# A change to a kernel

A Trainium2 kernel in raw Bass. Each change is traced through the code before it is run; then its result is given, and at the end why.

## The inputs

From the reference program:

~~~python
kernel_name = 'mk_gnn_resnorm_d2_gnn_r16_7bb477'
~~~

The reference program's inputs, by name, type and shape:

~~~text
x: float32 [625, 512]
src: int32 [10000]
dst: int32 [10000]
edge_attr_128: float32 [10000, 128]
edge_type_2: int32 [10000]
L0_gnn_W1: float32 [512, 640]
L0_gnn_b1: float32 [512]
L0_gnn_W2: float32 [512, 512]
L0_gnn_b2: float32 [512]
L0_gnn_W_ih: float32 [1536, 512]
L0_gnn_W_hh: float32 [1536, 512]
L0_gnn_b_ih: float32 [1536]
L0_gnn_b_hh: float32 [1536]
L0_gnn_gamma: float32 [512]
L0_gnn_beta: float32 [512]
L0_gnn_run_mean: float32 [512]
L0_gnn_run_var: float32 [512]
L1_gnn_basis1: float32 [30, 512, 512]
L1_gnn_att1: float32 [2, 30]
L1_gnn_gate_w1: float32 [2, 512, 1]
L1_gnn_root1: float32 [512, 512]
L1_gnn_bias1: float32 [512]
L1_gnn_basis2: float32 [30, 512, 512]
L1_gnn_att2: float32 [2, 30]
L1_gnn_gate_w2: float32 [2, 512, 1]
L1_gnn_root2: float32 [512, 512]
L1_gnn_bias2: float32 [512]
~~~

## The kernel

This version passes the check below. Parts that the changes do not touch are left out, as marked.

~~~python
from contextlib import ExitStack
import numpy as np
import concourse.bass as bass
from concourse import mybir
from concourse.alu_op_type import AluOpType as ALU
ACT = mybir.ActivationFunctionType
AX = mybir.AxisListType
F32 = mybir.dt.float32
F32R = mybir.dt.float32r
F16 = mybir.dt.float16
BF16 = mybir.dt.bfloat16
I32 = mybir.dt.int32
P = 128
N = 625
NT = 5
NP = NT * P
E = 10000
ET = 80
H = 512
KT = H // P
ED = 128
BASES = 30
REL = 2
UNIT = 4
UNITS = ET // UNIT
BEFORE = NT + UNITS + 1
EA_BANKS = (5, 7, 6, 6)
EARLY = 3
WIN = 32
WINS = NP // WIN
FOLD = P // WIN
# ... lines 32 to 40 left out
BLK = 8
OVER = BASES - GROUP
ROWS = 8
CONSTS = 4
WT = H // (BLK * ROWS)
HALF = NP // 2
RN = REL * NP
EXACT = 4096
PACK = 8
GPACK = 128
BN_EPS = 1e-5
LN_EPS = 1e-5
# ... lines 53 to 93 stand in the diff
class Jobs:
    def __init__(self):
        self.list = plan_jobs()
        self.at = {name: n for n, (name, _) in enumerate(self.list)}
        self.drains = {}
        count = {"A": 0, "V": 0}
# ... lines 100 to 106 stand in the diff
def gnn_kernel(nc, t):
    jobs = Jobs()
    ctx = ExitStack()
    with ctx:
        def sb(name, shape, dt=F32):
            return ctx.enter_context(nc.sbuf_tensor(name, shape, dt))
        def sem(name):
            return ctx.enter_context(nc.semaphore(name))
# ... lines 115 to 121 stand in the diff
        CT_r = sb("CT_r", [P, NT, RN], F32R)
        basis = sb("basis", [P, SLOTS, QTR, 2, H])
        with nc.sbuf_tensor("R", [P, NT * H], F32) as R:
            pass
        xT_lo = sb("xT_lo", [P, KT, NP], F32R)
        with nc.sbuf_tensor("RT", [P, KT, NP], F32) as RT:
            pass
        xT_hi = sb("xT_hi", [P, KT, NP], F32R)
# ... lines 130 to 136 stand in the diff
        with (nc.sbuf_tensor("x_kept", [P, 4608], F32),
              nc.sbuf_tensor("rhi", [P, 2, UNIT, H], F32R) as rhi,
              nc.sbuf_tensor("rlo", [P, 2, UNIT, H], F32R) as rlo,
              nc.sbuf_tensor("oh", [P, 2, UNIT, P], F32R) as oh):
            pass
# ... lines 142 to 155 stand in the diff
        etyp = sb("etyp", [P, ET], I32)
        dstf = sb("dstf", [P, ET])
# ... lines 158 to 172 left out
        sprow = sb("sprow", [1, 2, ET])
        uspan = sb("uspan", [1, 3, UNITS])
# ... lines 175 to 193 stand in the diff
        spread = x1[0:GROUP, 2, 2 * P:3 * P]
        sel = sb("sel", [P, 2, 4, 32])
        gate = sb("gate", [P, 2, 2 * NT])
# ... lines 197 to 200 left out
        ps = ctx.enter_context(nc.psum_tensor("ps", [P, 8, 512], F32))
# ... lines 202 to 211 left out
        win_cnt = X[:, 14304:14304 + WINS]
        fold = X[:, 14160:14160 + WIN]
# ... lines 214 to 223 stand in the diff
        span_in = sem("span_in")
        const_in = sem("const_in")
# ... lines 226 to 228 left out
        x_in = sem("x_in")
        w1b_in = sem("w1b_in")
        rows_in = sem("rows_in")
# ... lines 232 to 238 stand in the diff
        root_in = sem("root_in")
        root_hi_ready = sem("root_hi_ready")
        root_ready = sem("root_ready")
        gate_in = [sem("gate_in0"), sem("gate_in1")]
        gate_sums = sem("gate_sums")
        gates_ready = sem("gates_ready")
        w_hi_in = sem("w_hi_in")
# ... lines 246 to 249 left out
        dve_step = sem("dve_step")
# ... lines 251 to 261 left out
        fold_ready = sem("fold_ready")
# ... lines 263 to 275 left out
        lo_ready = sem("lo_ready")
        oh_ready = sem("oh_ready")
        next_ready = sem("next_ready")
        next_free = sem("next_free")
        sums_done = sem("sums_done")
        r_acc = sem("r_acc")
        var_ready = sem("var_ready")
        std_ready = sem("std_ready")
        r_drained = sem("r_drained")
        bank_full = sem("bank_full")
        drained = {"A": sem("act_drained"), "V": sem("dve_drained")}
        basis_used = sem("basis_used")
        n_ready = sem("n_ready")
        x1_sum = sem("x1_sum")
        sd_ready = sem("sd_ready")
        x1_ready = sem("x1_ready")
        early_full = sem("early_full")
        early_drained = sem("early_drained")
        upper_ready = sem("upper_ready")
        flag_ready = sem("flag_ready")
        ct_rounded = sem("ct_rounded")
        out_ready = sem("out_ready")
        def drained_by(eng, name):
            e, n = jobs.drains[name]
            eng.wait_ge(drained[e], n)
        def full(eng, name):
            eng.wait_ge(bank_full, jobs.at[name] + 1)
# ... lines 303 to 329 left out
        def _(sp):
# ... lines 331 to 334 left out
            for a, b in ((halves[:], t["halves"]), (bias_raw, t["bias"]), (picks_raw, t["picks"])):
                sp.dma_start(a, b).then_inc(bias_in, 16)
            for group in range(2):
                one_each = t["att"].rearrange("(b c) l r -> b c (l r)", c=QTR)
                sp.dma_start(att_rows[:, group], one_each[group * OVER:group * OVER + GROUP, 0]
                             ).then_inc(att_in, 16)
# ... lines 341 to 347 stand in the diff
                    sp.dma_start(gate_rows[layer][r], src.broadcast_to([P, KT, P])).then_inc(gate_in[layer], 16)
            def store_sources(n):
                sp.wait_ge(u_drained, n + 1)
                sp.dma_start(t["u"][n * P:(n + 1) * P, :], u_sb[:, n]).then_inc(u_out, 16)
# ... lines 352 to 372 left out
            sp.wait_ge(early_full, EARLY)
            for half in range(SLOTS):
                rows_of_half = basis_rows(0, EARLY, half).rearrange("p (g n) -> p g n", g=4)
                slot = basis[:, half].rearrange("p g s o -> p g (s o)")
# ... lines 377 to 386 stand in the diff
                    _, layer, tile = name
                    for _ in range(2):
# ... lines 389 to 401 stand in the diff
                if name == ("out", 0, NT - 1):
                    full(sp, name)
                    sp.dma_start(W2T[:], t["root"][1]).then_inc(root_in, 16)
            for n in range(NT):
                sp.wait_ge(out_ready, n + 1)
                sp.dma_start(t["out"][n * P:(n + 1) * P, :], h1[:, n]).then_inc(y_out, 16)
# ... lines 408 to 410 left out
        def _(pool):
# ... lines 412 to 419 left out
            def load_w(layer, r, part, into, done):
                src = t["w"][layer].rearrange("w (g r k c s) h o -> r k c h (w g) s o", g=4, r=REL, k=KT, c=2)
# ... lines 422 to 433 stand in the diff
            for r in (1, 0):
                load_w(1, r, 0, w_hi, w_hi_in)
                load_w(1, r, 1, w_lo, w_lo_in[r])
        @block.scalar
        def _(act):
# ... lines 439 to 453 left out
            for w in range(WINS):
# ... lines 455 to 462 left out
                if w == 2:
                    act.wait_ge(att_ready, 1)
                    for layer in range(2):
                        for r in range(REL):
                            for group in range(2):
                                for s in range(2):
                                    last = nc.scalar.activation(
# ... lines 470 to 475 stand in the diff
                        nc.scalar.copy(early_ev[i][:, 0], ps[:, 3 + i % 2]).then_inc(upper_ready, 1)
                    if w == min(EARLY_AT[i] + 4, WINS - 1):
                        act.wait_ge(early_drained, i + 1)
                        act.dma_start(t["w"][0][i], early_ev[i][:].bitcast(F32)).then_inc(w_out, 16)
            for u in range(UNITS):
                act.wait_ge(sums_done, u + 1)
# ... lines 482 to 487 stand in the diff
                nc.scalar.copy(R_v[:, n], ps[:, n]).then_inc(r_drained, 1)
            def deviation(turn):
# ... lines 490 to 516 stand in the diff
                        for n in range(NT):
# ... lines 518 to 544 stand in the diff
                    nc.scalar.activation(gate[:, 1, 2 * m:2 * m + 2], gate[:, 1, 2 * m:2 * m + 2],
                                         ACT.Sigmoid).then_inc(gates_ready, 1)
                if name in (("M", 0, 1, 0), ("M", 1, NT - 1, 1)):
                    act.wait_ge(root_in, 16 * (name[1] + 1))
# ... lines 549 to 557 stand in the diff
        def _(dve):
            steps = [0]
            def step(ins):
                steps[0] += 1
                ins.then_inc(dve_step, 1)
                dve.wait_ge(dve_step, steps[0])
# ... lines 564 to 630 left out
            for w in range(WINS):
# ... lines 632 to 642 left out
                if w == 1:
                    dve.wait_ge(span_row, 1)
                    dve.tensor_reduce(maskc[:], ident[:].rearrange("p (b c) -> p c b", c=BLK), AX.X, ALU.add)
# ... lines 646 to 651 stand in the diff
                                                   in1=bias_raw, op0=ALU.mult, op1=ALU.add).then_inc(bias_ready, 1)
                for i in range(EARLY):
# ... lines 654 to 687 left out
            def unit(u, bounds):
# ... lines 689 to 696 left out
                with dve.If(end > first + 1):
                    with dve.Fori(first + 1, end) as j:
                        dve.wait_ge(next_free, j + before + (UNITS - u + 1))
                        one_hots(oh_next[:], u, j).then_inc(next_ready, 1)
                if u < UNITS - 1:
                    add_rows(u + 1, range(UNIT - 1))
# ... lines 703 to 713 stand in the diff
                dve.bn_aggr(mv[:, 0], stat[:, 0]).then_inc(x1_sum, 1)
                dve.wait_ge(sd_ready, turn + 1)
# ... lines 716 to 741 stand in the diff
                dve.nop().then_inc(gate_sums, 1)
            for name, e in jobs.list:
                kind = name[0]
                bank = ps[:, jobs.bank(name)]
# ... lines 746 to 770 stand in the diff
                    elif kind == "xT":
                        cols = slice(name[2] * P, (name[2] + 1) * P)
                        dve.wait_ge(upper_ready, jobs.upper[name])
                        ins = dve.tensor_tensor(xT_lo[:, :, cols], bank.rearrange("p (k n) -> p k n", k=KT),
                                                xT_hi[:, :, cols].bitcast(F32), ALU.subtract)
# ... lines 776 to 782 stand in the diff
                if kind == "out" and name[1] == 0:
                    drained_by(dve, name)
                    gate_products(1, name[2])
                if name in (("M", 0, 1, 0), ("M", 1, NT - 1, 1)):
                    dve.wait_ge(root_hi_ready, name[1] + 1)
# ... lines 788 to 805 stand in the diff
        @block.tensor
        def _(pe):
            pe.nop().then_inc(ea_done, 2 * UNIT)
            pe.nop().then_inc(sums_done, 2)
            pe.nop().then_inc(extra_free, GPACK + 1)
            pe.nop().then_inc(next_free, BEFORE + 1)
# ... lines 812 to 842 left out
            def compose(bank, layer, tile, groups=(0, 1)):
                for group in groups:
                    c = 2 * (layer * WT + tile) + group
                    pe.wait_ge(basis_in[c % SLOTS], 16 * (c // SLOTS + 1 + 3 * (c >= SLOTS * EARLY)))
                    for s2 in range(2):
                        s = 2 * group + s2
                        for g in range(4):
                            mm = pe.matmul(bank[32 * g:32 * g + 32], sel[:, layer, s],
                                           basis[:, c % SLOTS, g, s2], start=(s == 0), stop=(s == 3),
                                           tile_position=(0, 32 * g))
                    if group == 0:
                        mm.then_inc(basis_used, 1)
                return mm
# ... lines 856 to 946 left out
            bounds = windows(pe, UNITS - 1)
# ... lines 948 to 955 stand in the diff
                    mm = pe.matmul(bank, a[:, k, m * P:(m + 1) * P], w[:, k], start=(start and i == 0),
                                   stop=(stop and i == len(terms) - 1))
                return mm
            for n, (name, _) in enumerate(jobs.list):
# ... lines 960 to 963 left out
                if n >= 8:
                    drained_by(pe, jobs.list[n - 8][0])
                if name == ("M", 0, 0, 0):
                    pe.wait_ge(flag_ready, 1)
                    many = pe.value_load(flag[0:1, 0:1], min_val=0, max_val=1)
                if kind == "RT":
                    pe.wait_ge(r_drained, name[1] + 1)
# ... lines 971 to 1013 stand in the diff
                elif kind == "xT":
                    _, layer, m = name
                    if layer == 0:
                        pe.wait_ge(x1_ready, m + 1)
# ... lines 1018 to 1030 left out
                elif kind == "out":
# ... lines 1032 to 1037 left out
                    def sources(counts, dt):
                        for q in range(NT * REL):
                            n, r = q // REL, q % REL
                            if m == 0:
                                drained_by(pe, ("M", layer, n, r))
# ... lines 1043 to 1049 stand in the diff
                    with pe.If(many > 0):
                        sources(CT, F32)
                    continue
                mm.then_inc(bank_full, 1)
# ... lines 1054 to 1066 left out
    for part in range(3):
# ... lines 1068 to 1074 left out
        "picks": np.stack([np.ones((P, P), f32), np.tile((np.arange(P)[:, None] % 4 > 1).astype(f32), (1, P))], axis=1),
# ... lines 1076 to 1082 left out
        "xT": k_tiles(x.T),
# ... lines 1084 to 1086 left out
        "W2T": k_tiles(a["L0_gnn_W2"].T),
        "WihT": k_tiles(a["L0_gnn_W_ih"].T),
        "WhhT": k_tiles(a["L0_gnn_W_hh"].T),
# ... lines 1090 to 1102 left out
        "iota": np.tile(np.arange(RN, dtype=np.float16), (P, 1)),
# ... lines 1104 to 1107 left out
    ins = {f"in_{k}": np.ascontiguousarray(v) for k, v in arrays.items()}
# ... lines 1109 to 1121 left out
~~~

## The check

Each version is built for the chip and then run in the instruction-level simulator with its race detector on. The run must end, and the outputs must be finite and agree with the reference within bounds. A version can fail by a data race, a semaphore race, a deadlock, NaN or inf, wrong values, a read of memory that it has not written, or a refusal by the build. The simulator fills memory that was never written with NaN and refuses most reads of bytes that still belong to an earlier tile. The race detector takes semaphore waits and drains, with what follows from them, as order. Queue order serves between TensorE's matmuls and transposes, except in the row-tile case below; on another engine it does not order a compute instruction's write after an earlier compute instruction's read, whatever the distance. It also counts as data races, when nothing orders them, two engines on one PSUM bank and 32-partition quadrant, reads included; two matmuls from different row tiles of one tiling mode into one bank and quadrant; and two Pool instructions in which different Q7 cores both read or both write the same 16 partitions, the cores being counted from each operand's start partition. A wait on an engine's compute instruction covers its earlier compute instructions. Most reads of SBUF or PSUM bytes last written under another tensor's name are refused, padding included.

## Change 1, to the kernel above

~~~diff
--- before.py
+++ after.py
@@ -53,41 +53,49 @@
 W_AFTER_M = ((1, 1), (1, 4), (0, 3))
 SLOTS = 2
 GATHERS = 2 * UNIT
+PARTS = (("WihT", 0), ("WhhT", 0), ("WhhT", 2), ("WihT", 2), ("WihT", 1), ("WhhT", 1))
 def plan_jobs():
-    jobs = [(("RT", n), "AV"[n % 2]) for n in range(NT)]
-    jobs += [(("cnt", 0), "V"), (("cnt", 1), "V")]
-    jobs += [(("agg", o, h), "AV"[h]) for o in range(KT) for h in range(2)]
-    composed = [(("w", layer, tile), "V") for layer in range(2) for tile in range(WT)]
-    for _ in range(EARLY):
-        composed.pop(0)
-    jobs.insert(0, composed.pop(0))
+    composed = [("w", layer, tile) for layer in range(2) for tile in range(WT)][EARLY:]
+    jobs = []
+    def compose():
+        if composed:
+            jobs.append((composed.pop(0), "V"))
+    compose()
+    jobs += [(("RT", n), "V") for n in range(NT)]
+    jobs += [(("agg", o, h), "V") for o in range(KT) for h in range(2)]
+    compose()
     for n in range(NT):
         jobs.append((("r", n), "A"))
-        if n < NT - 1:
-            jobs.append(composed.pop(0))
+        if n in (1, 3):
+            compose()
+    for n in range(NT):
+        jobs.append((("hn", n), "V"))
+        if n == 0:
+            compose()
+    for n in range(NT):
+        jobs.append((("in", n), "V"))
+        if n in (0, 3):
+            compose()
+    for n in range(NT):
         jobs.append((("z", n), "A"))
-        if n == NT - 1:
-            jobs.append(composed.pop(0))
-        jobs.append((("hn", n), "V"))
-        if n < NT - 1:
-            jobs.append(composed.pop(0))
-        jobs.append((("in", n), "V"))
-    jobs += [(("xT", 0, n), "V") for n in range(NT - 2)]
+        if n in (1, 3):
+            compose()
+        if n >= 2:
+            jobs.append((("xT", 0, n - 2), "V"))
     for layer in range(2):
         for r in (1, 0):
             for n in range(NT):
                 if (layer, r, n) == (0, 1, NT - 2):
                     jobs += [(("xT", 0, n), "V"), (("xT", 0, n + 1), "V")]
                 jobs.append((("M", layer, n, r), "V"))
-                if layer == 0 and (r, n) in W_AFTER_M and composed:
-                    jobs.append(composed.pop(0))
+                if layer == 0 and (r, n) in W_AFTER_M:
+                    compose()
         for n in range(NT):
             jobs.append((("out", layer, n), "AV"[layer]))
             if layer == 0:
                 if n >= 1:
                     jobs.append((("xT", 1, n - 1), "V"))
-                if composed:
-                    jobs.append(composed.pop(0))
+                compose()
         if layer == 0:
             jobs.append((("xT", 1, NT - 1), "V"))
     return jobs
@@ -100,7 +108,7 @@
         for name, e in self.list:
             count[e] += 1
             self.drains[name] = (e, count[e])
-        split = [name for name, _ in self.list if name[0] in ("w", "xT", "M")]
+        split = [name for name, _ in self.list if name[0] in ("w", "RT", "agg", "xT", "M")]
         self.upper = {name: n + 1 + EARLY for n, name in enumerate(split)}
     def bank(self, name):
         return (self.at[name] + 7) % 8
@@ -115,7 +123,10 @@
         x_sb = sb("x_sb", [P, NT, H])
         with nc.sbuf_tensor("xT", [P, KT, NP], F32) as xT:
             pass
-        root_hi = sb("root_hi", [P, KT * NP], F32R)[:, 0:KT * H].rearrange("p (k n) -> p k n", k=KT)
+        xT_low = sb("xT_low", [P, KT, NP], F32R)
+        root_hi = xT_low[:].rearrange("p k n -> p (k n)")[:, 0:KT * H].rearrange("p (k n) -> p k n", k=KT)
+        with nc.sbuf_tensor("RT_lo", [P, KT, NP], F32R) as RT_lo:
+            pass
         x1 = sb("x1", [P, NT, H])
         with nc.sbuf_tensor("CT", [P, NT, RN], F32) as CT:
             pass
@@ -130,7 +141,9 @@
         with nc.sbuf_tensor("W2T", [P, KT, H], F32) as W2T:
             pass
         root_lo = sb("root_lo", [P, KT, H], F32R)
-        bn = sb("bn", [P, 2, H])
+        with nc.sbuf_tensor("bn", [P, 2, H], F32) as bn:
+            pass
+        bn_r = sb("bn_r", [P, 2, H], F32R)
         ev = sb("ev", [P, 2, H], F32R)
         with nc.sbuf_tensor("X", [P, 14 * 1024], F32) as X:
             pass
@@ -142,14 +155,18 @@
         with (nc.sbuf_tensor("x_low", [P, 3072], F32),
               nc.sbuf_tensor("oh_next", [P, UNIT, P], F32R) as oh_next):
             pass
-        Mhi = sb("Mhi", [P, NT, REL, H], F32R)
-        Mlo = sb("Mlo", [P, NT, REL, H], F32R)
-        w_lo = sb("w_lo", [P, REL, KT, H], F32R)
+        Xr = sb("Xr", [P, 14 * 1024], F32R)
+        Mhi, Mlo = ([Xr[:, at:at + REL * H].rearrange("p (r n) -> p r n", r=REL) for at in places]
+                    for places in ((0, 1024, 2048, 3072, 12288), (4096, 5120, 6144, 7168, 13312)))
+        w_lo = Xr[:, 8192:12288].rearrange("p (r k n) -> p r k n", r=REL, k=KT)
         with nc.sbuf_tensor("bn_rows", [P, KT, H], F32) as bn_rows:
             pass
         w_hi = sb("w_hi", [P, REL, KT, H], F32R)
         work = X[:, 12032:14032]
-        iota = sb("iota", [P, RN], F16)
+        W2_hi = w_hi[:, 1]
+        with nc.sbuf_tensor("iota", [P, RN], F16) as iota:
+            pass
+        iota_r = sb("iota_r", [P, RN // 2], F32R)
         ident = sb("ident", [P, P])
         esrc = sb("esrc", [P, ET], I32)
         edst = sb("edst", [P, ET], I32)
@@ -175,19 +192,20 @@
         winf = sb("winf", [1, UNITS + 1])
         winp = sb("winp", [1, 2, UNITS])
         wins = sb("wins", [1, UNITS], I32)
-        flagf = sb("flagf", [1, 1])
+        flagf = sb("flagf", [1, 2])
         flag = sb("flag", [1, 1], I32)
-        rows = bn[0:1, 0]
-        gate_rows = [[RT[:, :, (NT - 2 + r) * P:(NT - 1 + r) * P] for r in range(REL)],
-                     [bn[:, r].rearrange("p (k n) -> p k n", k=KT) for r in range(REL)]]
-        dump = iota[:].bitcast(F32)[:, 0:H].rearrange("p (k n) -> p k n", k=KT)
+        rows = bn[0:4, 0]
+        b2 = bn_r[0:4, 1]
+        gate_rows = [[rows_of[:, r].rearrange("p (k n) -> p k n", k=KT) for r in range(REL)] for rows_of in (W2T, bn)]
+        dump = [part.rearrange("p (k n) -> p k n", k=KT) for part in (W2T[:, 3], iota[:].bitcast(F32)[:, 0:H])]
         bias = sb("bias", [P, 2, H], F32R)
         bias_raw = x1[:, 0:2]
         picks = sb("picks", [P, 2, P], F32R)
         picks_raw = x1[:, 2, 0:2 * P].rearrange("p (q n) -> p q n", q=2)
         halves = sb("halves", [P, 2])
         zer = RT[:, 0, 0:H // 2].bitcast(BF16)
-        cntrow = iota[0:1, :].bitcast(F32)
+        cnt = iota_r[0:4, :]
+        cnt_rest = X[0:4, 13824:13824 + HALF]
         maskc = sb("maskc", [P, BLK])
         att_rows = x1[0:GROUP, 2, 3 * P:3 * P + 4 * REL].rearrange("p (g x) -> p g x", g=2)
         att = sb("att", [P, 2, 2, REL])
@@ -214,10 +232,17 @@
         early_ev = [ev, xT_lo[:].rearrange("p k n -> p (k n)")[:, 0:2 * H].rearrange("p (q n) -> p q n", q=2),
                     xT_lo[:].rearrange("p k n -> p (k n)")[:, 2 * H:4 * H].rearrange("p (q n) -> p q n", q=2)]
         drowf = X[0:ET, 14032:14160]
-        WihT = X[:, 0:6144].rearrange("p (k n) -> p k n", k=KT)
-        WhhT = X[:, 6144:12288].rearrange("p (k n) -> p k n", k=KT)
-        gru = W2T
-        aggT = R[:, :].rearrange("p (k n) -> p k n", k=KT)
+        def k_rows(at):
+            return at.rearrange("p (k n) -> p k n", k=KT)
+        part_at = (0, 4096, 8192, None, 0, 4096)
+        part_raw = [bn_rows[:] if at is None else k_rows(X[:, at:at + KT * H]) for at in part_at]
+        part_lo = [w_hi[:, 0] if at is None else k_rows(Xr[:, at:at + KT * H]) for at in part_at]
+        part_hi = [w_hi[:, 1] if at is None else k_rows(Xr[:, at + KT * H:at + 2 * KT * H]) for at in part_at]
+        zed, spare = W2T[:, 2], W2T[:, 3]
+        agg_hi = [xT_lo[:, k] for k in range(KT)]
+        agg_lo = [Xr[:, 12288 + k * NP:12288 + (k + 1) * NP] for k in range(KT - 1)] + [iota_r[:]]
+        x_hi = [xT_hi[:, k] for k in range(KT)]
+        x_lo = [xT_low[:, k] for k in range(KT)]
         R_v = R[:, :].rearrange("p (m n) -> p m n", m=NT)
         h1 = x_sb
         idx_in = sem("idx_in")
@@ -232,7 +257,18 @@
         w2_in = sem("w2_in")
         bias_in = sem("bias_in")
         bias_ready = sem("bias_ready")
-        gru_in = sem("gru_in")
+        b2_parts = sem("b2_parts")
+        b2_ready = sem("b2_ready")
+        w2_hi_ready = sem("w2_hi_ready")
+        w2_ready = sem("w2_ready")
+        cnt_full = sem("cnt_full")
+        cnt_ready = sem("cnt_ready")
+        part_in = [sem(f"part_in{i}") for i in range(len(PARTS))]
+        part_hi_ready = sem("part_hi_ready")
+        part_ready = sem("part_ready")
+        x_hi_ready = sem("x_hi_ready")
+        x_lo_ready = sem("x_lo_ready")
+        bn_ready = sem("bn_ready")
         ea_in = [sem(f"ea_in{i}") for i in range(2)]
         gat_in = [sem(f"gat_in{i}") for i in range(GATHERS)]
         basis_in = [sem(f"basis_in{i}") for i in range(SLOTS)]
@@ -341,7 +377,7 @@
             for c in range(SLOTS):
                 load_basis(sp, c)
             sp.dma_start(W1bT, t["W1bT"]).then_inc(w1b_in, 16)
-            sp.dma_start(rows, t["rows"]).then_inc(rows_in, 16)
+            sp.dma_start(rows, t["rows"].broadcast_to([4, H])).then_inc(rows_in, 16)
             def load_gate_rows(layer):
                 for r in range(REL):
                     src = t["gw"][layer][:, r].rearrange("a (k n) -> a k n", k=KT)
@@ -377,10 +413,9 @@
                 for g in range(4):
                     load_attributes(plain + 4 * half + g)
                     sp.dma_start(slot[:, g], rows_of_half[:, g]).then_inc(basis_in[half], 16)
-            sp.wait_ge(r_drained, NT)
-            sp.dma_start(WihT, t["WihT"]).then_inc(gru_in, 16)
-            sp.dma_start(WhhT, t["WhhT"]).then_inc(gru_in, 16)
-            sp.dma_start(x_sb[:], t["x"]).then_inc(x_in, 16)
+            def load_part(i):
+                which, q = PARTS[i]
+                sp.dma_start(part_raw[i], t[which][:, :, q * H:(q + 1) * H]).then_inc(part_in[i], 16)
             nb = SLOTS * (EARLY + 1)
             for name, _ in jobs.list:
                 if name[0] == "w":
@@ -389,13 +424,25 @@
                         if nb < 2 * WT * 2:
                             load_basis(sp, nb)
                             nb += 1
+                    if (layer, tile) == (0, EARLY):
+                        sp.wait_ge(r_drained, NT)
+                        for i in range(3):
+                            load_part(i)
+                        sp.dma_start(x_sb[:], t["x"]).then_inc(x_in, 16)
                     drained_by(sp, name)
                     sp.dma_start(t["w"][layer][tile], ev[:].bitcast(F32)).then_inc(w_out, 16)
                 if name == ("agg", KT - 1, 1):
                     full(sp, name)
                     load_gate_rows(0)
-                if name == ("in", NT - 1):
-                    sp.wait_ge(x1_ready, NT)
+                if name == ("r", 0):
+                    sp.wait_ge(bn_ready, 1)
+                    load_part(3)
+                if name == ("r", NT - 1):
+                    full(sp, name)
+                    load_part(4)
+                    load_part(5)
+                if name == ("z", NT - 1):
+                    sp.wait_ge(gate_sums, NT)
                     load_gate_rows(1)
                 if name == ("M", 0, NT - 1, 1):
                     sp.dma_start(W2T[:], t["root"][0]).then_inc(root_in, 16)
@@ -422,12 +469,14 @@
                 for k in range(KT):
                     for c in range(2):
                         nc.gpsimd.dma_start(into[64 * c:64 * c + 64, r, k], src[r, k, c, part]).then_inc(done, 16)
+            pool.wait_ge(w2_hi_ready, KT)
+            nc.gpsimd.tensor_tensor(root_lo[:], W2T[:], W2_hi.bitcast(F32), ALU.subtract).then_inc(w2_ready, 1)
             pool.wait_ge(w_out, 16 * WT)
-            pool.wait_ge(x1_sum, 1)
-            for r in range(REL):
-                load_w(0, r, 0, w_hi, w_hi_in)
+            full(pool, ("hn", NT - 1))
             load_w(0, 1, 1, w_lo, w_lo_in[1])
             full(pool, ("in", NT - 1))
+            for r in (1, 0):
+                load_w(0, r, 0, w_hi, w_hi_in)
             load_w(0, 0, 1, w_lo, w_lo_in[0])
             pool.wait_ge(w_out, 2 * 16 * WT)
             full(pool, ("M", 0, NT - 1, 0))
@@ -470,6 +519,11 @@
                                         sel[:, layer, 2 * group + s, 16 * r + s:16 * r + 16:2], maskc[:], ACT.Copy,
                                         scale=att[:, group, layer, r:r + 1])
                     last.then_inc(sel_ready, 1)
+                if w == 14:
+                    act.wait_ge(rows_in, 16)
+                    nc.scalar.copy(b2, rows).then_inc(b2_parts, 1)
+                    act.wait_ge(b2_parts, 1)
+                    nc.scalar.activation(rows, rows, ACT.Copy, scale=halves[0:4, 0:1]).then_inc(b2_parts, 1)
                 for i in range(EARLY):
                     if w == EARLY_AT[i] + 1:
                         act.wait_ge(early_full, i + 1)
@@ -482,6 +536,10 @@
                 for s in range(UNIT):
                     act.wait_ge(pre_ready, u * UNIT + s + 5)
                     nc.scalar.activation(rhi[:, u % 2, s], pre[:, s], ACT.Relu).then_inc(hi_ready, 1)
+                if UNITS - 8 <= u < UNITS - 8 + KT:
+                    k = u - (UNITS - 8)
+                    act.wait_ge(w2_in, 16)
+                    nc.scalar.copy(W2_hi[:, k], W2T[:, k]).then_inc(w2_hi_ready, 1)
             act.wait_ge(w_out, 16 * EARLY)
             for n in range(NT):
                 act.wait_ge(r_acc, 1)
@@ -490,27 +548,29 @@
                 act.wait_ge(x1_sum, turn + 1)
                 nc.scalar.activation(sd[:, 0, 0:1], mv[:, 0, 1:2], ACT.Sqrt,
                                      bias=epst[:, 0:1]).then_inc(sd_ready, 1)
+            def split_part(i):
+                act.wait_ge(part_in[i], 16)
+                nc.scalar.copy(part_hi[i], part_raw[i]).then_inc(part_hi_ready, 1)
+            def open_gate(m):
+                act.wait_ge(gate_sums, m + 1)
+                nc.scalar.activation(gate[:, 0, 2 * m:2 * m + 2], gate[:, 0, 2 * m:2 * m + 2],
+                                     ACT.Sigmoid).then_inc(gates_ready, 1)
             nw = EARLY
             for name, e in jobs.list:
                 kind = name[0]
                 bank = ps[:, jobs.bank(name)]
                 if e == "A":
                     full(act, name)
-                    if kind == "RT":
-                        ins = nc.scalar.copy(RT[:, :, name[1] * P:(name[1] + 1) * P],
-                                             bank.rearrange("p (k n) -> p k n", k=KT))
-                    elif kind == "agg":
-                        ins = nc.scalar.copy(aggT[:, name[1], 0:HALF], bank[:, 0:HALF])
-                    elif kind in "rz":
+                    if kind == "r":
+                        ins = nc.scalar.activation(x1[:, name[1]], bank, ACT.Sigmoid)
+                    elif kind == "z":
                         if name[1] >= 1:
                             act.wait_ge(x1_sum, name[1])
-                        ins = nc.scalar.activation(gru[:, "rz".index(kind)], bank, ACT.Sigmoid)
+                        ins = nc.scalar.activation(zed, bank, ACT.Sigmoid)
                     elif kind == "out":
                         ins = nc.scalar.activation(h1[:, name[2]], bank, ACT.Relu)
                     ins.then_inc(drained["A"], 1)
-                if name == ("agg", KT - 1, 1):
-                    act.wait_ge(var_ready, 1)
-                    nc.scalar.activation(bn[:, 0], bn[:, 1], ACT.Sqrt).then_inc(std_ready, 1)
+                if name == ("hn", 1):
                     act.wait_ge(flag_ready, 1)
                     many = act.value_load(flag[0:1, 0:1], min_val=0, max_val=1)
                     with act.If(many < 1):
@@ -518,27 +578,55 @@
                             nc.scalar.copy(CT_r[:, n], CT[:, n]).then_inc(ct_rounded, 1)
                     with act.If(many > 0):
                         act.nop().then_inc(ct_rounded, NT)
-                if kind in ("w", "xT", "M"):
+                if kind in ("w", "RT", "agg", "xT", "M"):
                     full(act, name)
                     if kind == "w":
                         act.wait_ge(w_out, 16 * nw)
                         nw += 1
                         ins = nc.scalar.copy(ev[:, 0], bank)
+                    elif kind == "RT":
+                        ins = nc.scalar.copy(xT_hi[:, :, name[1] * P:(name[1] + 1) * P],
+                                             bank.rearrange("p (k n) -> p k n", k=KT))
+                    elif kind == "agg":
+                        _, o, h = name
+                        ins = nc.scalar.copy(agg_hi[o][:, h * HALF:(h + 1) * HALF], bank[:, 0:HALF])
                     elif kind == "xT":
                         ins = nc.scalar.copy(xT_hi[:, :, name[2] * P:(name[2] + 1) * P],
                                              bank.rearrange("p (k n) -> p k n", k=KT))
                     else:
                         _, layer, m, r = name
-                        act.wait_ge(gates_ready, 1 if layer == 0 else m + 2)
+                        act.wait_ge(gates_ready, layer * NT + m + 1)
                         if layer == 1:
                             full(act, ("out", 0, NT - 1))
-                        ins = nc.scalar.activation(Mhi[:, m, r], bank, ACT.Copy,
+                        ins = nc.scalar.activation(Mhi[m][:, r], bank, ACT.Copy,
                                                    scale=gate[:, layer, 2 * m + r:2 * m + r + 1])
                     ins.then_inc(upper_ready, 1)
+                if name == ("agg", KT - 2, 0):
+                    split_part(0)
+                if name == ("agg", KT - 1, 0):
+                    split_part(1)
+                if name == ("agg", KT - 1, 1):
+                    for m in range(NT):
+                        cols = slice(m * P, (m + 1) * P)
+                        nc.scalar.copy(xT_hi[:, :, cols], xT[:, :, cols]).then_inc(x_hi_ready, 1)
+                    act.wait_ge(var_ready, 1)
+                    nc.scalar.activation(bn[:, 0], bn[:, 1], ACT.Sqrt).then_inc(std_ready, 1)
+                if name == ("r", 1):
+                    split_part(2)
+                if name == ("r", NT - 1):
+                    split_part(3)
+                if name == ("in", 0):
+                    split_part(4)
+                if name == ("in", 2):
+                    split_part(5)
+                if kind == "z":
+                    if name[1] >= 1:
+                        open_gate(name[1] - 1)
+                    if name[1] < NT - 1:
+                        deviation(name[1])
                 if name == ("xT", 0, NT - 3):
                     deviation(NT - 1)
-                    act.wait_ge(gate_sums, NT)
-                    nc.scalar.activation(gate[:, 0], gate[:, 0], ACT.Sigmoid).then_inc(gates_ready, 1)
+                    open_gate(NT - 1)
                 if kind == "xT" and name[1] == 1:
                     m = name[2]
                     act.wait_ge(gate_sums, NT + m + 1)
@@ -549,9 +637,7 @@
                     nc.scalar.copy(root_hi, W2T[:]).then_inc(root_hi_ready, 1)
                 if kind == "in":
                     drained_by(act, name)
-                    nc.scalar.activation(gru[:, 3], gru[:, 2], ACT.Tanh).then_inc(n_ready, 1)
-                    if name[1] < NT - 1:
-                        deviation(name[1])
+                    nc.scalar.activation(x1[:, name[1]], x1[:, name[1]], ACT.Tanh).then_inc(n_ready, 1)
                 if kind == "out" and name[1] == 1:
                     deviation(NT + name[2])
         @block.vector
@@ -646,6 +732,10 @@
                     dve.tensor_copy(sprow[:, 0:2], ps[0:1, 4, 0:2 * ET].rearrange("p (q t) -> p q t", q=2))
                     step(dve.tensor_copy(att[:].rearrange("p g l r -> p (g l r)"), ps[:, 4, 256:256 + 4 * REL]))
                     dve.memset(att[0:(2 * GROUP - BASES) * BLK, 1], 0.0).then_inc(att_ready, 1)
+                if w == 16:
+                    dve.wait_ge(b2_parts, 2)
+                    nc.vector.scalar_tensor_tensor(out=b2, in0=b2.bitcast(F32), scalar=halves[0:4, 1:2],
+                                                   in1=rows, op0=ALU.mult, op1=ALU.add).then_inc(b2_ready, 1)
                 if w == 2:
                     dve.wait_ge(bias_parts, 2)
                     nc.vector.scalar_tensor_tensor(out=bias[:], in0=bias[:].bitcast(F32), scalar=halves[:, 1:2],
@@ -703,11 +793,24 @@
                 return ahead
             add_rows(0, range(UNIT - 1))
             drain_early(EARLY - 1)
+            dve.tensor_reduce(fold, ident[:].rearrange("p (q d) -> p d q", q=FOLD), AX.X, ALU.add
+                              ).then_inc(fold_ready, 1)
             bounds = windows(dve, 0)
             for u in range(UNITS):
                 bounds = unit(u, bounds)
-            dve.tensor_reduce(fold, ident[:].rearrange("p (q d) -> p d q", q=FOLD), AX.X, ALU.add
-                              ).then_inc(fold_ready, 1)
+            dve.wait_ge(cnt_full, 1)
+            halves_of = [(ps[0:4, 6 - q, 0:HALF], cnt[:, q * HALF:(q + 1) * HALF]) for q in range(2)]
+            for q, (raw, into) in enumerate(halves_of):
+                dve.tensor_reduce(flagf[:, q:q + 1], raw[0:1], AX.X, ALU.max)
+                step(dve.tensor_copy(into, raw))
+            for raw, into in halves_of:
+                step(nc.vector.scalar_tensor_tensor(out=cnt_rest, in0=into.bitcast(F32), scalar=-2.0, in1=raw,
+                                                    op0=ALU.mult, op1=ALU.add))
+                nc.vector.scalar_tensor_tensor(out=into, in0=cnt_rest, scalar=picks[0:4, 1, 0:1].bitcast(F32),
+                                               in1=into.bitcast(F32), op0=ALU.mult, op1=ALU.add
+                                               ).then_inc(cnt_ready, 1)
+            dve.tensor_scalar(flag[:], flagf[:, 0:1], flagf[:, 1:2], float(EXACT), ALU.max, ALU.is_gt
+                              ).then_inc(flag_ready, 1)
             def layer_norm(rows_in, rows_out, turn, done):
                 dve_bn = dve.bn_stats(stat[:, 0], rows_in)
                 step(dve_bn)
@@ -716,26 +819,32 @@
                 step(dve.reciprocal(sd[:, 0, 1:2], sd[:, 0, 0:1]))
                 dve.tensor_scalar(rows_out, rows_in, mv[:, 0, 0:1], sd[:, 0, 1:2], ALU.subtract,
                                   ALU.mult).then_inc(done, 1)
+            def split_part(i):
+                dve.wait_ge(part_hi_ready, i + 1)
+                dve.tensor_tensor(part_lo[i], part_raw[i], part_hi[i].bitcast(F32), ALU.subtract
+                                  ).then_inc(part_ready, 1)
+            def mix(n):
+                drained_by(dve, ("in", n))
+                dve.wait_ge(x_in, 16)
+                dve.wait_ge(n_ready, n + 1)
+                dve.tensor_tensor(spare, x_sb[:, n], bn[:, 0], ALU.mult)
+                nc.vector.scalar_tensor_tensor(out=x_sb[:, n], in0=x_sb[:, n], scalar=2.0, in1=bn[:, 1],
+                                               op0=ALU.mult, op1=ALU.add)
+                step(dve.tensor_tensor(x1[:, n], x1[:, n], bn[:, 0], ALU.mult))
+                dve.tensor_tensor(x_sb[:, n], x_sb[:, n], x1[:, n], ALU.add)
+                step(dve.tensor_tensor(x1[:, n], spare, x1[:, n], ALU.subtract))
             def update(n):
-                drained_by(dve, ("in", n))
-                dve.wait_ge(n_ready, n + 1)
                 drained_by(dve, ("z", n))
-                dve.wait_ge(x_in, 16)
-                step(dve.tensor_tensor(gru[:, 2], x_sb[:, n], gru[:, 3], ALU.subtract))
-                step(dve.tensor_tensor(gru[:, 2], gru[:, 1], gru[:, 2], ALU.mult))
-                step(dve.tensor_tensor(gru[:, 3], gru[:, 2], gru[:, 3], ALU.add))
-                step(dve.tensor_tensor(gru[:, 2], gru[:, 3], bn[:, 0], ALU.mult))
-                step(dve.tensor_tensor(gru[:, 2], gru[:, 2], bn[:, 1], ALU.add))
-                step(nc.vector.scalar_tensor_tensor(out=gru[:, 3], in0=x_sb[:, n], scalar=2.0,
-                                                    in1=gru[:, 2], op0=ALU.mult, op1=ALU.add))
-                layer_norm(gru[:, 3], x1[:, n], n, x1_ready)
+                step(dve.tensor_tensor(x1[:, n], zed, x1[:, n], ALU.mult))
+                step(dve.tensor_tensor(x1[:, n], x1[:, n], x_sb[:, n], ALU.add))
+                layer_norm(x1[:, n], x1[:, n], n, x1_ready)
                 dve.wait_ge(x1_ready, n + 1)
                 gate_products(0, n)
             def gate_products(layer, m):
                 dve.wait_ge(gate_in[layer], 16 * REL)
                 for r in range(REL):
                     last = nc.vector.scalar_tensor_tensor(
-                        out=dump, in0=(x1, h1)[layer][:, m].rearrange("p (k n) -> p k n", k=KT),
+                        out=dump[layer], in0=(x1, h1)[layer][:, m].rearrange("p (k n) -> p k n", k=KT),
                         scalar=1.0, in1=gate_rows[layer][r], op0=ALU.mult,
                         op1=ALU.mult, accum_out=gate[:, layer, 2 * m + r:2 * m + r + 1])
                     step(last)
@@ -746,25 +855,28 @@
                 if e == "V":
                     full(dve, name)
                     if kind == "RT":
-                        ins = dve.tensor_copy(RT[:, :, name[1] * P:(name[1] + 1) * P],
-                                              bank.rearrange("p (k n) -> p k n", k=KT))
-                    elif kind == "cnt":
-                        a, b = ((0, 3), (3, NT))[name[1]]
-                        ins = dve.tensor_copy(cntrow[0:1, a * P:b * P], bank[0:1, 0:(b - a) * P])
+                        cols = slice(name[1] * P, (name[1] + 1) * P)
+                        dve.wait_ge(upper_ready, jobs.upper[name])
+                        ins = dve.tensor_tensor(RT_lo[:, :, cols], bank.rearrange("p (k n) -> p k n", k=KT),
+                                                xT_hi[:, :, cols].bitcast(F32), ALU.subtract)
                     elif kind == "agg":
-                        ins = dve.tensor_copy(aggT[:, name[1], HALF:NP], bank[:, 0:HALF])
+                        _, o, h = name
+                        cols = slice(h * HALF, (h + 1) * HALF)
+                        dve.wait_ge(upper_ready, jobs.upper[name])
+                        ins = dve.tensor_tensor(agg_lo[o][:, cols], bank[:, 0:HALF],
+                                                agg_hi[o][:, cols].bitcast(F32), ALU.subtract)
                     elif kind == "hn":
                         drained_by(dve, ("r", name[1]))
-                        ins = dve.tensor_tensor(gru[:, 2], bank, gru[:, 0], ALU.mult)
+                        ins = dve.tensor_tensor(x1[:, name[1]], bank, x1[:, name[1]], ALU.mult)
                     elif kind == "in":
                         drained_by(dve, ("hn", name[1]))
-                        ins = dve.tensor_tensor(gru[:, 2], bank, gru[:, 2], ALU.add)
+                        ins = dve.tensor_tensor(x1[:, name[1]], bank, x1[:, name[1]], ALU.add)
                     elif kind == "M":
                         _, layer, m, r = name
                         dve.wait_ge(upper_ready, jobs.upper[name])
                         ins = nc.vector.scalar_tensor_tensor(
-                            out=Mlo[:, m, r], in0=bank, scalar=gate[:, layer, 2 * m + r:2 * m + r + 1],
-                            in1=Mhi[:, m, r].bitcast(F32), op0=ALU.mult, op1=ALU.subtract)
+                            out=Mlo[m][:, r], in0=bank, scalar=gate[:, layer, 2 * m + r:2 * m + r + 1],
+                            in1=Mhi[m][:, r].bitcast(F32), op0=ALU.mult, op1=ALU.subtract)
                     elif kind == "w":
                         dve.wait_ge(upper_ready, jobs.upper[name])
                         ins = dve.tensor_tensor(ev[:, 1], bank, ev[:, 0].bitcast(F32), ALU.subtract)
@@ -776,7 +888,23 @@
                     elif kind == "out":
                         ins = dve.tensor_tensor(h1[:, name[2]], bank, x1[:, name[2]], ALU.add)
                     ins.then_inc(drained["V"], 1)
-                if kind == "in" and name[1] < NT - 1:
+                if name == ("agg", KT - 2, 0):
+                    split_part(0)
+                if name == ("agg", KT - 1, 0):
+                    split_part(1)
+                if name == ("r", 1):
+                    split_part(2)
+                if name == ("r", NT - 1):
+                    split_part(3)
+                if kind == "in" and name[1] >= 1:
+                    mix(name[1] - 1)
+                if name == ("in", 0):
+                    split_part(4)
+                if name == ("in", 2):
+                    split_part(5)
+                if name == ("z", 0):
+                    mix(NT - 1)
+                if kind == "z" and name[1] < NT - 1:
                     update(name[1])
                 if name == ("xT", 0, NT - 3):
                     update(NT - 1)
@@ -788,18 +916,20 @@
                     dve.tensor_tensor(root_lo[:], W2T[:], root_hi.bitcast(F32), ALU.subtract
                                       ).then_inc(root_ready, 1)
                 if name == ("agg", KT - 1, 1):
+                    for m in range(NT):
+                        cols = slice(m * P, (m + 1) * P)
+                        dve.wait_ge(x_hi_ready, m + 1)
+                        dve.tensor_tensor(xT_low[:, :, cols], xT[:, :, cols], xT_hi[:, :, cols].bitcast(F32),
+                                          ALU.subtract).then_inc(x_lo_ready, 1)
                     dve.wait_ge(const_in, 16 * CONSTS)
-                    step(dve.tensor_scalar(bn[:, 1], bn_rows[:, 3], BN_EPS, None, ALU.add))
-                    dve.nop().then_inc(var_ready, 1)
+                    dve.tensor_scalar(bn[:, 1], bn_rows[:, 3], BN_EPS, None, ALU.add).then_inc(var_ready, 1)
+                if name == ("r", 0):
                     dve.wait_ge(std_ready, 1)
                     step(dve.reciprocal(bn[:, 1], bn[:, 0]))
                     step(dve.tensor_tensor(bn[:, 0], bn[:, 1], bn_rows[:, 0], ALU.mult))
                     step(dve.tensor_tensor(bn[:, 1], bn[:, 0], bn_rows[:, 2], ALU.mult))
-                    step(dve.tensor_tensor(bn[:, 1], bn_rows[:, 1], bn[:, 1], ALU.subtract))
-                if name == ("cnt", 1):
-                    drained_by(dve, name)
-                    step(dve.tensor_reduce(flagf[:], cntrow[0:1, 0:NP], AX.X, ALU.max))
-                    dve.tensor_scalar(flag[:], flagf[:], float(EXACT), None, ALU.is_gt).then_inc(flag_ready, 1)
+                    dve.tensor_tensor(bn[:, 1], bn_rows[:, 1], bn[:, 1], ALU.subtract).then_inc(bn_ready, 1)
+                    dve.wait_ge(bn_ready, 1)
                 if kind == "out" and name[1] == 1:
                     drained_by(dve, name)
                     layer_norm(h1[:, name[2]], h1[:, name[2]], NT + name[2], out_ready)
@@ -948,8 +1078,14 @@
             name = jobs.list[0][0]
             pe.wait_ge(pre_ready, ET + 4)
             compose(ps[:, jobs.bank(name)], name[1], name[2]).then_inc(bank_full, 1)
+            pe.wait_ge(fold_ready, 1)
+            for w in range(WINS):
+                q, d = w // (WINS // 2), w % (WINS // 2)
+                mm = pe.matmul(ps[0:4, 6 - q, d * WIN:(d + 1) * WIN], win_cnt[:, w:w + 1].broadcast_to([P, 4]), fold,
+                               start=True, stop=True)
+            mm.then_inc(cnt_full, 1)
             sums(UNITS - 1, bounds)
-            pe.matmul(ps[:, 6, 0:64], zer[:, 0:P], zer[:, 0:64], start=True, stop=True).then_inc(r_acc, 1)
+            pe.matmul(ps[:, 5, H - 64:H], zer[:, 0:P], zer[:, 0:64], start=True, stop=True).then_inc(r_acc, 1)
             def products(bank, m, hi, lo, start=True, stop=False):
                 terms = [(a, w, k) for a, w in ((xT_hi, hi), (xT_hi, lo), (xT_lo, hi)) for k in range(KT)]
                 for i, (a, w, k) in enumerate(terms):
@@ -971,43 +1107,41 @@
                     for k in range(KT):
                         mm = pe.transpose(bank[:, k * P:(k + 1) * P], R_v[:, name[1], k * P:(k + 1) * P],
                                           ident[:])
-                elif kind == "cnt":
-                    pe.wait_ge(fold_ready, 1)
-                    a, b = ((0, 3 * FOLD), (3 * FOLD, WINS))[name[1]]
-                    for w in range(a, b):
-                        mm = pe.matmul(bank[0:1, (w - a) * WIN:(w - a + 1) * WIN], win_cnt[:, w:w + 1], fold,
-                                       start=True, stop=True)
                 elif kind == "agg":
                     _, o, h = name
                     if (o, h) == (0, 0):
                         for q in range(NT):
                             drained_by(pe, ("RT", q))
-                        drained_by(pe, ("cnt", 1))
-                        pe.wait_ge(rows_in, 16)
-                        pe.wait_ge(w2_in, 16)
+                        pe.wait_ge(cnt_ready, 2)
+                        pe.wait_ge(b2_ready, 1)
+                        pe.wait_ge(w2_ready, 1)
                     cols = slice(h * HALF, (h + 1) * HALF)
-                    pe.matmul(bank[:, 0:HALF], rows[0:1, o * P:(o + 1) * P], cntrow[0:1, cols],
-                              start=True, stop=False)
-                    for k in range(KT):
-                        mm = pe.matmul(bank[:, 0:HALF], W2T[:, k, o * P:(o + 1) * P], RT[:, k, cols],
-                                       start=False, stop=(k == KT - 1))
+                    pe.matmul(bank[:, 0:HALF], b2[:, o * P:(o + 1) * P], cnt[:, cols], start=True, stop=False)
+                    terms = [(a, w, k) for a, w in ((xT_hi, W2_hi), (RT_lo, W2_hi), (xT_hi, root_lo)) for k in range(KT)]
+                    for i, (a, w, k) in enumerate(terms):
+                        mm = pe.matmul(bank[:, 0:HALF], w[:, k, o * P:(o + 1) * P], a[:, k, cols],
+                                       start=False, stop=(i == len(terms) - 1))
                 elif kind in ("r", "z", "hn", "in"):
                     m = name[1]
-                    if kind == "r" and m == 0:
-                        pe.wait_ge(gru_in, 32)
-                        drained_by(pe, ("agg", KT - 1, 0))
-                        drained_by(pe, ("agg", KT - 1, 1))
+                    if kind == "r" and m in (0, 2):
+                        drained_by(pe, ("agg", KT - 1, m // 2))
                     q = {"r": 0, "z": 1, "hn": 2, "in": 2}[kind]
-                    cols = slice(q * H, (q + 1) * H)
                     if kind == "hn":
                         add_bias(bank, 0, q, pick=1)
                     else:
                         add_bias(bank, 0, q, 4 if kind in "rz" else 2)
-                    parts = [(aggT, WihT)] * (kind != "hn") + [(xT, WhhT)] * (kind != "in")
-                    for i, (a, w) in enumerate(parts):
-                        for k in range(KT):
-                            mm = pe.matmul(bank, a[:, k, m * P:(m + 1) * P], w[:, k, cols], start=False,
-                                           stop=(i == len(parts) - 1 and k == KT - 1))
+                    parts = {"r": (0, 1), "hn": (2,), "in": (3,), "z": (4, 5)}[kind]
+                    for i in parts:
+                        if m == 0:
+                            pe.wait_ge(part_ready, i + 1)
+                        if i == 1:
+                            pe.wait_ge(x_lo_ready, m + 1)
+                        hi, lo = (agg_hi, agg_lo) if PARTS[i][0] == "WihT" else (x_hi, x_lo)
+                        terms = [(a, w, k) for a, w in ((hi, part_hi[i]), (hi, part_lo[i]), (lo, part_hi[i]))
+                                 for k in range(KT)]
+                        for j, (a, w, k) in enumerate(terms):
+                            mm = pe.matmul(bank, a[k][:, m * P:(m + 1) * P], w[:, k], start=False,
+                                           stop=(i == parts[-1] and j == len(terms) - 1))
                 elif kind == "w":
                     _, layer, tile = name
                     mm = compose(bank, layer, tile)
@@ -1043,7 +1177,7 @@
                             for half in (Mhi, Mlo):
                                 last = q == NT * REL - 1 and half is Mlo
                                 mm = pe.matmul(bank, counts[:, n, r * NP + m * P:r * NP + (m + 1) * P],
-                                               half[:, n, r].bitcast(dt), start=False, stop=last)
+                                               half[n][:, r].bitcast(dt), start=False, stop=last)
                         mm.then_inc(bank_full, 1)
                     with pe.If(many < 1):
                         sources(CT_r, F32R)
~~~

### Trace

1. The hunks, in the diff's order.
 - `plan_jobs`: the "cnt" jobs go; RT and agg become "V" with a ScalarE upper half; r, hn, in and z run in separate phases; `split` gains RT and agg.
 - Tensors: `xT_low`, `RT_lo`, `bn_r`, `Xr`, `iota_r`; Mhi, Mlo and w_lo become slices of `Xr`; `flagf` is [1,2]; rows, b2 and cnt have four partitions.
 - Semaphores: b2, w2, cnt, part, x_hi, x_lo and bn ones are added; `gru_in` goes.
 - SP: part loads and gate rows move. Pool: a W2 low-half subtract is added, and weight loads are reordered.
 - ScalarE and VectorE: splits, mix and update. TensorE: counts into `ps[0:4, 6-q]`, and three-term float32r products.

2. Job order, run by hand. With layer 0 tiles 3..7 and layer 1 tiles 0..7, WT = 512/64 = 8, so `composed` holds 13. List: 0 w(0,3); 1-5 RT; 6-13 agg; 14 w(0,4); 15 r0; 16 r1; 17 w(0,5); 18 r2; 19 r3; 20 w(0,6); 21 r4; 22 hn0; 23 w(0,7); 24-27 hn1..4; 28 in0; 29 w(1,0); 30 in1; 31 in2; 32 in3; 33 w(1,1); 34 in4; 35 z0; 36 z1; 37 w(1,2); 38 z2; 39 xT0; 40 z3; 41 w(1,3); 42 xT1; 43 z4; 44 xT2. Four remain: three after M, then one after out. Thirteen in all, so none is lost.

3. Banks are (n+7)%8. Job 0 takes bank 7, RT 0..4 take banks 0..4, and agg starts at bank 5. Does the RT0 transpose overwrite R sums in bank 0? It waits `r_drained` >= 1, and `R_v[:, n]` was copied from `ps[:, n]`, so bank 0 is free. RT4 uses bank 4 after five drains. The zero matmul moves to bank 5, columns 448..511.

4. The counts use banks 6 and 5, and `EA_BANKS` is (5, 7, 6, 6). Could a bank still be in use? The compose into bank 7 follows `pre_ready >= ET + 4`, so every edge-attribute preparation is finished. Banks 5 and 6 have therefore been read. The count matmuls write columns 0..319 (ten windows of 32). The zero matmul in bank 5 could meet VectorE reading `raw` of q = 1, which is bank 5. VectorE reads `ps[0:4, 5]` after `cnt_full`, whereas TensorE proceeds through `sums(UNITS - 1)` and then writes all 128 partitions of bank 5. What orders these? `sums(UNITS-1)` waits for one-hots and low halves of unit 19. VectorE makes those in `unit(19, ...)`, which precedes `dve.wait_ge(cnt_full, 1)` in program order. So the last `sums` waits can all be met before VectorE reaches the count reads.

5. The printed lines are followed for any wait between them. VectorE: `bounds = unit(u, bounds)` for u = 19, then `dve.wait_ge(cnt_full, 1)`, then reduces and copies of bank 6 and bank 5, and then `scalar_tensor_tensor` with `in1=raw`. TensorE: `mm.then_inc(cnt_full, 1)`, `sums(UNITS - 1, bounds)`, then `pe.matmul(ps[:, 5, H - 64:H], ...)`. Between them TensorE has no `cnt_ready` wait; that wait stands at the first agg job. The matmul covers partitions 0..127 of bank 5, and the VectorE read covers partitions 0..3 of bank 5. Columns differ, but the Trainium skill's PSUM page says that two engines in one bank and quadrant collide whatever the columns, and the check counts it likewise.

6. Could the left-out body of `sums` hold such an order? Its counterpart VectorE signals are raised in `unit`, before the count block, and nothing in the count block signals except `dve_step`, `cnt_ready` and `flag_ready`. `sums` is also called for earlier units, so it has no natural place for a `cnt_ready` wait. Is `zer` an input that implies a later event? It is `RT[:, 0, 0:H // 2].bitcast(BF16)`, set early. Does `sums` wait on `r_acc` or similar? The value is raised only by the zero matmul. No printed wait orders the pair.

7. Does the zero matmul perhaps need bank 5 because bank 6 is read as well? Either bank would meet the reads. TensorE next does RT0, waiting `r_drained` 1, which follows `r_acc`; that chain runs through ScalarE only. The first agg job, into bank 5, comes after `cnt_ready` >= 2, so that one is ordered. The zero matmul alone is exposed.

8. `Xr` capacity: places up to 13312+1024 = 14336 fit. `agg_lo` covers 12288..14207 for three tiles, since 3*640 = 1920, and the fourth is `iota_r`, 640 wide. `cnt` is `iota_r[0:4]`, and agg (3,0) overwrites it from VectorE while agg (3,1) still has to read `cnt[:, 320:640]`. The write covers columns 0..319 after agg(3,0) is full, and earlier jobs read those columns before. The second write follows agg(3,1). Disjoint halves close it.

9. M into `Xr`: Mhi[0] at 0 is part 0/4's low half, last read by z. ScalarE writes it after the M bank is full, later than z4 on TensorE. `w_lo` at 8192..12287: part_lo[2] (at 8192) and part_hi[2] (at 10240) are read by hn; Pool waits for hn4 full. `w_hi`: part 3 is read by in, and Pool waits for in4 full. Part 4 at 0 and part 5 at 4096 load after r4 is full. All of these hold.

10. Gate rows of layer 0 go to `W2T[:, 0:2]` after agg(3,1) is full. Pool's subtract read W2T, and TensorE waited `w2_ready` before agg, so this is ordered. `zed` and `spare` are `W2T[:, 2:4]`; they are written after that too. `dump[0]` is `spare`, used after the last mix read in x1, with a step between. The layer 0 root load into W2T comes at M(0,4,1), after z and the gates.

11. Float32r operands: `b2`, `cnt`, parts and halves are written under F32R names before the matmuls. In `mix(n)`, `x_sb` is read and then overwritten by the next VectorE instruction; the second write of x_sb follows a step. The first pair has `spare` reading x_sb[:, n], then an instruction writing x_sb[:, n] with no wait. The check says queue order does not order a write after an earlier read on VectorE. The intervening wait is absent, so this is a second exposed pair: `dve.tensor_tensor(spare, x_sb[:, n], bn[:, 0], ALU.mult)` against `out=x_sb[:, n]`.

12. Weighing. The bank 5 pair (VectorE count reads, TensorE zero matmul) is met first and has no printed order; the `mix` write after read is unordered on every schedule. Neither depends on values, and the waits traced for the job order allow progress. The forecast is a data race, most likely reported at PSUM bank 5 or at `x_sb[:, n]` in `mix`.

Verdict before the run: it fails with a data race (chance of passing: 12 in 100).

### Result

The version failed with a data race.

~~~text
PsumBankConflict: PSUM bank conflict (core 0): DVE READ(ps) and the earlier PE WRITE(ps) both use PSUM bank 5, partitions 0-31, and nothing orders them: the earlier instruction is PE instruction #547 and engine DVE is only synchronized with PE instructions through #537.
Prior Instruction I-8617 :  PE Matmult out=[dt.float32@ps_set+3008:[[4096, 128], [1, 64]]] in=[dt.bfloat16@RT_set:[[5120, 128], [1, 64]], dt.bfloat16@RT_set:[[5120, 128], [1, 128]]] start_tensor_calc=True stop_tensor_calc=True tile_size=(128, 128) tile_position=(0, 0)  update:S[r_acc]++1
Current Instruction I-5394 : DVE TensorReduce wait:S[dve_step]>=26 out=[dt.float32@flagf_set+1:[[2, 1], [1, 1]]] in=[dt.float32@ps_set+2560:[[4096, 1], [1, 320]]] op=AluOpType.max axis=AxisListType.X 
~~~

## Trying a fix

Steps 4 to 6 found it: PE #547 is the zero matmul into bank 5, and DVE's `flagf` reduce is ordered only through #537. TensorE needs `cnt_ready` first. Step 11's slip recurs: `cnt_rest` and, in `mix`, `x1` are rewritten after unwaited reads; likely `iota` under `cnt` too.

~~~diff
--- before.py
+++ after.py
@@ -802,7 +802,7 @@
             halves_of = [(ps[0:4, 6 - q, 0:HALF], cnt[:, q * HALF:(q + 1) * HALF]) for q in range(2)]
             for q, (raw, into) in enumerate(halves_of):
-                dve.tensor_reduce(flagf[:, q:q + 1], raw[0:1], AX.X, ALU.max)
+                step(dve.tensor_reduce(flagf[:, q:q + 1], raw[0:1], AX.X, ALU.max))
                 step(dve.tensor_copy(into, raw))
-            for raw, into in halves_of:
+            for q, (raw, into) in enumerate(halves_of):
                 step(nc.vector.scalar_tensor_tensor(out=cnt_rest, in0=into.bitcast(F32), scalar=-2.0, in1=raw,
                                                     op0=ALU.mult, op1=ALU.add))
@@ -810,4 +810,5 @@
                                                in1=into.bitcast(F32), op0=ALU.mult, op1=ALU.add
                                                ).then_inc(cnt_ready, 1)
+                dve.wait_ge(cnt_ready, q + 1)
             dve.tensor_scalar(flag[:], flagf[:, 0:1], flagf[:, 1:2], float(EXACT), ALU.max, ALU.is_gt
                               ).then_inc(flag_ready, 1)
@@ -828,9 +829,9 @@
                 dve.wait_ge(x_in, 16)
                 dve.wait_ge(n_ready, n + 1)
-                dve.tensor_tensor(spare, x_sb[:, n], bn[:, 0], ALU.mult)
+                step(dve.tensor_tensor(spare, x_sb[:, n], bn[:, 0], ALU.mult))
                 nc.vector.scalar_tensor_tensor(out=x_sb[:, n], in0=x_sb[:, n], scalar=2.0, in1=bn[:, 1],
                                                op0=ALU.mult, op1=ALU.add)
                 step(dve.tensor_tensor(x1[:, n], x1[:, n], bn[:, 0], ALU.mult))
-                dve.tensor_tensor(x_sb[:, n], x_sb[:, n], x1[:, n], ALU.add)
+                step(dve.tensor_tensor(x_sb[:, n], x_sb[:, n], x1[:, n], ALU.add))
                 step(dve.tensor_tensor(x1[:, n], spare, x1[:, n], ALU.subtract))
             def update(n):
@@ -1086,4 +1087,5 @@
             mm.then_inc(cnt_full, 1)
             sums(UNITS - 1, bounds)
+            pe.wait_ge(cnt_ready, 2)
             pe.matmul(ps[:, 5, H - 64:H], zer[:, 0:P], zer[:, 0:64], start=True, stop=True).then_inc(r_acc, 1)
             def products(bank, m, hi, lo, start=True, stop=False):
~~~

The second `cnt_ready` increment comes from the last VectorE instruction that reads bank 5, so the zero matmul follows every count read. VectorE reaches it after `cnt_full`, which TensorE raises earlier, so no cycle appears. The added waits on VectorE only look back at its own work. The reuse of `Xr`, `iota_r` and `W2T` in later phases has not yet been run; a fault there, or in left-out lines, is the main risk. Chance of passing: 72 in 100.

The patched version passed the check.

The run confirms that the bank 5 pair is cured; no chip ran the patched version. The zero matmul, and with it ScalarE's copies of R, gives up its overlap with the count reads. "the last VectorE instruction that reads bank 5" is false: that increment's instruction reads `cnt_rest`, and the one before it reads `raw`. The wait still serves, since it covers VectorE's earlier instructions. Nothing tested the four added VectorE waits alone. The one for `iota` guesses at left-out lines; the check's rule on a write after an earlier read asks for the other three, but no run shows a race without them.

## Why change 1 failed

The check's rule, which the Trainium skill's PSUM page bears out, goes by bank and quadrant, so disjoint columns give no protection. In the earlier kernel the zero matmul used bank 6. The cnt jobs came after it on TensorE, and VectorE read them only after `bank_full`.

A chip can be harmed too: an overlap in time raises `PSUM_COLLISION` and spoils reads. Whether the two overlap in time was not run.

The trace in hindsight. The forecast was right, by the right cause: steps 4 and 5 found the exact pair. The `mix` pair of steps 11 and 12 follows from the check's rule, but no message reports it, and the patched version adds its waits there untested on their own. Nor does its pass settle anything about a chip. The trace missed the reuse of `cnt_rest` and the rewrite of `x1` in `mix` after an unwaited read, which the patched version orders with waits; no run shows either reported. Step 6 rested on the left-out body of `sums`; the message confirms that nothing there orders the pair. Step 4's claim that banks 5 and 6 "have therefore been read" also leaned on unseen `pre_ready` lines.

To carry over. When a block that reads PSUM is moved earlier, or a helper matmul changes bank, list every access by another engine to that bank and the same quadrants that comes after the semaphore the reader waits on, and find the wait that holds each back until the reads are done; disjoint columns do not help.
